# A change to a kernel

A Trainium2 kernel in raw Bass. Each change is traced through the code before it is run; then its result is given, and at the end why.

## The inputs

From the reference program:

~~~python
kernel_name = 'mk_hybrid_d1_jaxref_r8_9d45ff'
~~~

The reference program's inputs, by name, type and shape:

~~~text
L0_attn_a_x: float32 [8, 256, 128]
L0_attn_a_norm_scale: float32 [128]
L0_attn_a_in_w: float32 [128, 512]
L0_attn_a_in_b: float32 [512]
L0_attn_a_conv_w: float32 [4, 256]
L0_attn_a_conv_b: float32 [256]
L0_attn_a_xproj_w: float32 [256, 96]
L0_attn_a_dt_w: float32 [64, 256]
L0_attn_a_dt_b: float32 [256]
L0_attn_a_A_log: float32 [256, 16]
L0_attn_a_D: float32 [256]
L0_attn_a_out_w: float32 [256, 128]
L0_attn_a_out_b: float32 [128]
L0_attn_b_W_uv: float32 [128, 640]
L0_attn_b_b_uv: float32 [640]
L0_attn_b_gamma: float32 [2, 128]
L0_attn_b_beta: float32 [2, 128]
L0_attn_b_W_out: float32 [256, 128]
L0_attn_b_b_out: float32 [128]
L0_ffn_router_w: float32 [128, 8]
L0_ffn_w_gate: float32 [8, 128, 352]
L0_ffn_w_up: float32 [8, 128, 352]
L0_ffn_w_down: float32 [8, 352, 128]
~~~

## The kernel

This version passes the check below. Parts that the changes do not touch are left out, as marked.

~~~python
from contextlib import ExitStack
import concourse.bass as bass
from concourse import mybir
ALU = mybir.AluOpType
ACT = mybir.ActivationFunctionType
AX = mybir.AxisListType
F32 = mybir.dt.float32
F32R = mybir.dt.float32r
I32 = mybir.dt.int32
U32 = mybir.dt.uint32
P = 128
H = 128
T = 256
S = 8
NC = T // P
IT = 2
NS = 16
KC = 4
PAD = KC - 1
RK = 64
XP = 128
# ... lines 22 to 29 left out
NP = RP + NE
FILLS = 2 * NP + NE
NSUM = 2
NR0 = 3
NARROW = 1
ROWS = P
LOW = 32
HALF = 11 * P
COMB = NE * NC
NR = 4
NDA = 12
NST = 3
NCH = 3
CH = 4
EPS = 1e-5
# ... lines 45 to 56 stand in the diff
AT = {"second": 34.79, "norm": -4.82, "norm2": -0.41, "route": 0.77, "pair": 1.666, "down": 19.37, "expert": 1.526,
      "attend_norm": 0.93, "attend": 9.46, "attend_stretch": 1.443, "in": -145.26, "in_stretch": 1.709,
      "soft": -118.45, "early": -85.35, "early_step": 1.192, "late": -50.3, "late_step": 1.705, "scan": -77.19,
      "state": 4.201, "rows": 19.67, "dx": -5.39, "y0": -23.72, "m_out": -2.1, "m_gate": 3.1, "weights": -92.85}
PERIOD = 70.0
M_IN = {"m_stats": -1.8, "m_pow": -1.69, "m_nb": 0.04, "m_norm": 1.05, "m_turn": 1.91, "m_hi": 2.73, "m_lo": 3.18,
        "m_ph": 4.41, "m_pad": 5.67, "m_tap0": 6.43, "m_mul1": 5.59, "m_add1": 6.52, "m_mul2": 8.31, "m_add2": 8.69,
        "m_mul3": 8.7, "m_add3": 9, "m_h": 11.98, "m_xp": 13.65, "m_xe": 16.84, "bc_out": 21.18, "m_dt": 16.57, "m_bias": 6.0}
M_SOFT = {"m_abs": 7.44, "m_e": 9.01, "m_u": 9.7, "m_ln": 12.83, "m_v": 10.18, "m_pos": 12.47, "m_delta": 13.99}
M_GATE = {"m_pg": -2.62, "m_g": -1.21}
M_OUT = {"m_gate": 3.28, "m_out": 4.54, "m_res": 6.76}
NORM = {"n_stats": -0.39, "n_pow": 0.52, "n_nb": 2.24, "n_norm": 2.31, "n_turn": 3.82, "n_hi": 5.18, "n_lo": 4.61}
ROUTE = {"r_logits": -0.14, "r_top": 0.73, "r_index": 0.99, "r_th": 1.49, "r_w2": 1.94, "r_spread": 1.85,
         "r_weight": 2}
ATTEND = {"a_pb": -0.48, "a_b": -0.53, "a_qk": 0.98, "a_pu": 0.63, "a_u": 1.21, "a_sc": 1.77, "a_rl": 3.08,
          "a_sq": 3.73, "a_pv": 5.45, "a_v": 6.01, "a_av": 7.47, "a_ua": 9.31, "a_wo": 9.06, "a_x": 11.82, "a_bias": 5.0}
PAIR = {"gate": -0.06, "up": 1.07, "silu": 1.1, "inner": 2.04}
EXPERT = {"down": 0.81, "combine": 5.6}
EARLY = {"f1": [-2.9, -0.8, -0.1, 0.1], "f2": [1.8, 0.2, 0.3, 0.8, 0.8, 0.1, -1.0, -0.2],
         "scan": [0.6, -2.4, -1.9, -0.1], "state": [-0.065, 0.015, -0.017], "in": [-11.6, -1.1, -5.0, -0.2],
# ... lines 77 to 85 stand in the diff
         "m_lo": [0.1, -46.6, -0.3], "m_ph": [-4.4, -52.2, 1.3], "m_pad": [-0.2, -43.5, -0.8],
         "m_tap0": [0.8, -33.0, 0.1], "m_mul1": [0, -9.0, -0.0], "m_add1": [-6.5, -4.6, -1.5],
         "m_mul2": [-31.5, -2.77, -1.1], "m_add2": [-35.9, -3.0, -0.6], "m_mul3": [-3.1, 5.3, 0],
         "m_add3": [4.6, 8.8, 0], "m_h": [1.4, -0.1, 3.0], "m_xp": [-2.3, 8.7, 6.8], "m_xe": [-3.3, 7.2, -3.3],
         "bc_out": [-4.7, 4.8, -0.6], "m_dt": [5.5, 11.6, 3.3], "m_abs": [-4.7, -4.46, -12.3],
         "m_e": [0.1, -3.93, -5.4], "m_u": [0.5, -2.4, 1.7], "m_ln": [1.5, -5.2, 3.4], "m_v": [-7.1, 6.4, 1.4],
         "m_pos": [-1.5, 4.8, 0.5], "m_delta": [1.5, 9.2, -1.5], "m_gate": [0.2, 1.8, -1.1],
         "m_out": [0.1, 3.0, -0.3], "m_res": [-0.6, 0.1, 2.0], "m_dx": [-0.9, 2.9, 2.6], "m_y0": [5.8, 4.5, 7.8],
         "m_pg": [-65.8, 1.4, -2.3], "m_g": [37.4, -2.3, 0], "m_bias": [0, 0, 0]}
PACE = {
        "first": [-1.67, -3.17, -0.19, -1.68, -0.69, -0.75, -2.22, -0.11, -2.68, -3.12, -3.36, -4.47, -7.22, -6.73, -7.69, -10.14],
        "second": [0.18, 0.77, 0.96, -0.67, -0.43, 2.63, 1.52, 0.56, 1.46, 0.42, -0.22, 0.94, 0.2, -1.75, -2.32, 1.82],
        "third": [1.8, 0.2, 1.02, -0.62, -0.55, -0.5, -0.86, -0.36, -1.0, 3.38, 1.76, 1.27, -0.67, -0.75, -2.56, -2.6],
        "later": [0, 0.39, 2.32, 3.73, 1.82, 0.87, 2.31, 0.48, 0.47, -0.91, 0.48, 0.22, 0.63, -0.71, 0.51, -0.32]}
STATE = {"dbx": -2.07, "scan": -0.33, "mulC": 1.21, "sum": 4.35}
def start_of(s, which):
    last = s == S - 1
# ... lines 103 to 106 left out
QUEUE = sorted(((s, which) for s in range(S) for which in (1, 2)), key=lambda f: start_of(*f))
PLACE = {f: q for q, f in enumerate(QUEUE)}
def build_plan():
    plan = []
    def put(at, table, arg, stretch=1.0):
# ... lines 112 to 115 left out
    for q, (s, which) in enumerate(QUEUE):
# ... lines 117 to 121 left out
        for g in range(NE // GROUP):
            plan.append((at + AT["pair"] * (RP + g) + PAIR["inner"] + 0.2, "move", (q, g)))
        for e in range(NE):
            put(at + AT["down"] + AT["expert"] * e, EXPERT, (q, e))
        if which == 2:
            plan.append((at + AT["second"], "store", s))
    for s in range(S):
        f = PERIOD * s
        a = f + PERIOD if s < S - 1 else start_of(s - 1, 2)
# ... lines 131 to 134 left out
        scan = f + AT["scan"] + moved("scan", s)
        step = AT["state"] * (1 + moved("state", s))
        for n in range(NS):
# ... lines 138 to 143 left out
            plan.append((f + at, "decay", (s, n)))
            put(scan + step * n + PACE[("first", "second", "third", "later")[min(s, 3)]][n], STATE, (s, n))
        put(scan, {"m_dx": AT["dx"], "m_y0": AT["y0"]}, s)
        for c in range(NS // CH):
            plan.append((scan + step * (CH * c - 8) + AT["rows"], "rows", (s, c)))
        put(scan + step * NS + AT["m_out"], M_OUT, s)
        put(scan + AT["m_gate"], M_GATE, s)
    put(-PERIOD * 2 + AT["in"] - 60, {"setup": 0}, 0)
    put(AT["in"] + moved("in", 0), TAPS, 0)
    put(AT["in"] + moved("in", 0), WEIGHTS, 0)
    return [(name, arg) for _, name, arg in sorted(plan, key=lambda entry: entry[0])]
def norm_order(schedule):
    return {arg: l for l, arg in enumerate(arg for name, arg in schedule if name == "n_stats")}
# ... lines 157 to 162 left out
def build(nc, x, vecs, in_w, xproj_w, dt_w, out_w, gate_w, up_w, down_w, uv_w, wo_w, row_b, bias_rows, router_w, out):
    schedule = build_plan()
    norms = norm_order(schedule)
    with ExitStack() as ctx:
        def sb(name, shape, dt=F32):
            return ctx.enter_context(nc.sbuf_tensor(name, shape, dt))
# ... lines 169 to 172 left out
        bc = nc.dram_tensor("bc", (S, 2 * NS * T), F32).ap()
# ... lines 174 to 178 left out
        bias = sb("bias", [P, 2, H])
# ... lines 180 to 189 left out
        xpw = sb("xpw", [P, IT, XP])
        dtw = sb("dtw", [RK + 1, IT * P])
        outw = sb("outw", [P, IT, H])
# ... lines 193 to 203 left out
        X = sb("X", [P, S, NC, H])
# ... lines 205 to 216 left out
        gact = sb("gact", [P, IT, T])
        xe = sb("xe", [P, T])
        sp_e = sb("sp_e", [P, IT, T])
        sp_u = sb("sp_u", [P, IT, T])
        sp_p = sb("sp_p", [P, IT, T])
        delta = sb("delta", [P, IT, T])
        rows_ring = sb("rows_ring", [P, NCH * CH * 2 * T])
        rowsbc = rows_ring[:].rearrange("p (r n k t) -> p r n k t", r=NCH, n=CH, k=2)
        dA = sb("dA", [P, NDA, IT, T])
        st = sb("st", [P, NST, IT, T])
        yacc = sb("yacc", [P, 2, IT, T])
        n_bn = sb("n_bn", [P, NC, 6])
# ... lines 229 to 235 stand in the diff
        top8 = sb("top8", [P, NC, 8])
        idx8 = sb("idx8", [P, NC, 8], U32)
        half = sb("half", [P, NC])
        dth = sb("dth", [P, NC])
        w2 = sb("w2", [P, NC, 2])
        spread_w = sb("spread_w", [P, NC, 2, NE])
        wts = sb("wts", [P, 2, NC, NE])
        sg = sb("sg", [P, 2, 2, T])
        inner_ring = sb("inner_ring", [P, NP * 2 * T])
        inner = inner_ring[:].rearrange("p (r b t) -> p r b t", r=NP, b=2)
        moved_rows = sb("moved_rows", [REM, NE // GROUP, T])
        at_base, at_q, at_k = sb("at_base", [P, T]), sb("at_q", [P, T]), sb("at_k", [P, T])
        at_uv = sb("at_uv", [P, 4 * T])
        at_u = at_uv[:, 0:2 * T].rearrange("p (a t) -> p a t", a=2)
        at_v = at_uv[:, 2 * T:].rearrange("p (a t) -> p a t", a=2)
        at_s = sb("at_s", [P, 2, T])
# ... lines 252 to 258 stand in the diff
        def states_in(u, n):
            return two(rot[1]) if u == 0 and n % 2 else dbxps
        def v(col, n=1):
            return vec[:, col:col + n]
        def place(q, k):
            if q < NARROW:
                return NR0, q * FILLS + k
            return NR, (q - NARROW) * FILLS + k
        def bank_of(q, k):
            banks, i = place(q, k)
            return rot[NR - banks + i % banks]
        def emptied(q, k):
# ... lines 271 to 274 left out
            else:
                i -= banks
            q, k = first + i // FILLS, i % FILLS
            if k >= 2 * NP:
                return s["f_x"], COMB * q + NC * (k - 2 * NP + 1)
            return s["f_in" if k % 2 else "f_sg"], q * NP + k // 2 + 1
        def each(a):
            return a.unsqueeze(3).broadcast_to([P, NC, 2, NE])
        def run_schedule(share):
            for name, arg in schedule:
                if name in share:
                    share[name](arg)
# ... lines 287 to 313 stand in the diff
                    sp.dma_start(down[0:rows, :, k, :],
                                 down_w[:, k * P:k * P + rows, :].rearrange("e p h -> p e h")).then_inc(s["d_down"], 16)
            def bc_out(u):
                sp.wait_ge(s["m_xe"], u + 1)
                sp.dma_start(bc[u].rearrange("(r t) -> r t", t=T), xe[96:128, :]).then_inc(s["d_bc"], 16)
            def rows(arg):
                u, c = arg
                g = u * (NS // CH) + c
                if c == 0:
                    sp.wait_ge(s["d_bc"], 16 * (u + 1))
# ... lines 324 to 329 stand in the diff
                dst = rows_ring[:, (g % NCH) * CH * 2 * T:(g % NCH + 1) * CH * 2 * T]
                sp.dma_start(dst, src).then_inc(d_row[g % NCH], 16)
            def move(arg):
                q, g = arg
                if q:
                    sp.wait_ge(s["f_dn"], NE * (q - 1) + GROUP * (g + 1))
                for k in range(GROUP - 1):
                    r = g * (GROUP - 1) + k
                    if k == 0 or r % 2 == 0:
                        sp.wait_ge(s["f_in"], NP * q + r // 2 + 1)
                    sp.dma_start(moved_rows[32 * k:32 * (k + 1), g, :], inner[REM:P, r // 2, r % 2, :]).then_inc(s[f"d_mv{g}"], 16)
            def store(k):
# ... lines 342 to 349 stand in the diff
        def _(pool):
            def setup(_):
                nc.gpsimd.memset(ident[:], 0.0).then_inc(s["w_zero"], 1)
                pool.wait_ge(s["w_zero"], 1)
                nc.gpsimd.affine_select(out=ident[:], in_=ident[:], compare_op=ALU.not_equal, fill=1.0, base=0,
                                        pattern=[[-1, P]], channel_multiplier=1).then_inc(s["w_const"], 1)
                nc.gpsimd.memset(neghalf[:], -0.5).then_inc(s["w_zero"], 1)
                nc.gpsimd.memset(one_at[:], 0.0).then_inc(s["w_zero"], 1)
                nc.gpsimd.iota(iota_i[:], pattern=[[1, NE]], base=0, channel_multiplier=0).then_inc(s["w_iota"], 1)
                pool.wait_ge(s["w_zero"], 3)
                nc.gpsimd.affine_select(out=one_at[:], in_=one_at[:], compare_op=ALU.not_equal, fill=1.0, base=-RK,
                                        pattern=[[0, 1]], channel_multiplier=1).then_inc(s["w_msk"], 1)
# ... lines 362 to 364 left out
            def n_pow(arg):
                l = norms[arg]
                pool.wait_ge(s["n_var"], l + 1)
                if l:
                    pool.wait_ge(s["n_xm"], l)
                nc.gpsimd.tensor_tensor(n_r[:], n_ve[:, :, 0], neghalf[:], ALU.pow).then_inc(s["n_rstd"], 1)
            def m_bias(u):
                if u == 0:
                    pool.wait_ge(s["d_bias"], 16)
                pool.wait_ge(s["m_xm"], u + 1)
                nc.gpsimd.tensor_tensor(X[:, u], X[:, u], bias[:, 0:1, :].broadcast_to([P, NC, H]), ALU.add).then_inc(s["m_bs"], 1)
            def a_bias(a):
                pool.wait_ge(s["n_xm"], norms["a", a] + 1)
                nc.gpsimd.tensor_tensor(X[:, a], X[:, a], bias[:, 1:2, :].broadcast_to([P, NC, H]), ALU.add).then_inc(s["a_bs"], 1)
            def r_weight(q):
                pool.wait_ge(s["r_w2"], q + 1)
                pool.wait_ge(s["r_sp"], q + 1)
                nc.gpsimd.tensor_tensor(spread_w[:], spread_w[:], each(w2[:]), ALU.mult).then_inc(s["r_pw"], 1)
                pool.wait_ge(s["r_pw"], q + 1)
                if q > 1:
                    pool.wait_ge(s["f_x"], COMB * (q - 1))
                nc.gpsimd.tensor_tensor(wts[:, q % 2], spread_w[:, :, 0], spread_w[:, :, 1], ALU.add).then_inc(s["r_w"], 1)
            def conv_product(k):
                def product(u):
# ... lines 389 to 395 left out
                    nc.gpsimd.tensor_tensor(tap[:], xpad[:, :, k:k + T], w, ALU.mult).then_inc(s["m_tap"], 1)
# ... lines 397 to 406 left out
            def m_delta(u):
# ... lines 408 to 410 left out
                pool.wait_ge(s["m_ln"], u + 1)
# ... lines 412 to 414 left out
            def mulC(arg):
# ... lines 416 to 418 left out
                row = rowsbc[:, (i // CH) % NCH, n % CH, 1:2, :].broadcast_to([P, IT, T])
                nc.gpsimd.tensor_tensor(st[:, i % NST], st[:, i % NST], row, ALU.mult).then_inc(s["m_p"], 1)
            def sum_states(arg):
# ... lines 422 to 426 left out
                if n == 0:
                    pool.wait_ge(s["m_y0"], u + 1)
# ... lines 429 to 431 left out
            def m_gate(u):
# ... lines 433 to 436 left out
                nc.gpsimd.tensor_tensor(yacc[:, u % 2], yacc[:, u % 2], gact[:], ALU.mult).then_inc(s["m_yg"], 1)
            run_schedule({"setup": setup, "m_pow": m_pow, "n_pow": n_pow, "r_weight": r_weight, "m_bias": m_bias, "a_bias": a_bias, "m_mul1": conv_product(1), "m_add1": conv_sum(1),
                          "m_mul2": conv_product(2), "m_add2": conv_sum(2), "m_mul3": conv_product(3), "m_add3": conv_sum(3), "m_delta": m_delta, "mulC": mulC,
                          "sum": sum_states, "m_gate": m_gate})
        @block.scalar
        def _(act):
# ... lines 443 to 448 left out
            def setup(_):
                table("exp")
                act.wait_ge(s["d_vecs"], 16)
                nc.scalar.activation(A[:].rearrange("p a n -> p (a n)"), v(V_ALOG, IT * NS), ACT.Exp).then_inc(s["w_A"], 1)
            def split_in(_):
                act.wait_ge(s["d_inw"], 16)
                nc.scalar.copy(inw_hi[:], in_raw).then_inc(s["w_inhi"], 1)
            def split_rows(_):
                act.wait_ge(s["d_rowb"], 32)
                act.wait_ge(s["w_edge"], 1)
                nc.scalar.copy(rowb[0:1, :], rowb_raw[0:1, :])
                nc.scalar.copy(rowb[LOW:LOW + 1, :], rowb_raw[LOW:LOW + 1, :]).then_inc(s["w_bhi"], 1)
            def split_gate(k):
                def part(_):
                    act.wait_ge(s["d_gate"], 16)
                    half = slice(k * HALF, (k + 1) * HALF)
                    nc.scalar.copy(gate_hi[:, half], gate_raw[:, half]).then_inc(s["w_gh"], 1)
                return part
            def split_up(k):
                def part(_):
                    act.wait_ge(s["d_up"], 16)
                    half = slice(k * HALF, (k + 1) * HALF)
                    nc.scalar.copy(up_hi[:, half], up_raw[:, half]).then_inc(s["w_uh"], 1)
                return part
            def split_uv(_):
                act.wait_ge(s["d_rw"], 16)
                nc.scalar.copy(rw_hi, rw_raw[:]).then_inc(s["w_vh"], 1)
                act.wait_ge(s["d_uv"], 16)
                nc.scalar.copy(uv_hi[:], uv_raw).then_inc(s["w_vh"], 1)
            def m_norm(u):
# ... lines 479 to 481 left out
                for c in range(NC):
                    ins = nc.scalar.activation(m_xn[:, c, :], X[:, u, c, :], ACT.Identity, bias=m_b[:, c, 0:1],
                                               scale=m_r[:, c:c + 1])
                ins.then_inc(s["m_xm"], 1)
            def m_hi(u):
# ... lines 487 to 489 left out
                nc.scalar.activation(m_xhi[:], mamba(u)[:, 0:T], ACT.Copy, scale=v(V_NS)).then_inc(s["m_hi"], 1)
            def m_pad(u):
                act.wait_ge(s["m_ph"], u + 1)
                if u == 0:
                    act.wait_ge(s["w_edge"], 1)
                elif u == 1:
# ... lines 496 to 498 left out
                for it in range(IT):
                    ins = nc.scalar.activation(xpad[:, it, PAD:], two(mamba(u))[:, it], ACT.Identity, bias=v(V_INB + it))
                ins.then_inc(s["m_pad"], 1)
            def m_tap0(u):
# ... lines 503 to 505 left out
                for it in range(IT):
                    ins = nc.scalar.activation(conv[:, it], xpad[:, it, 0:T], ACT.Identity, bias=v(V_CB + it),
                                               scale=v(V_CW + it * KC))
                ins.then_inc(s["m_tap0"], 1)
            def m_h(u):
# ... lines 511 to 515 left out
                if u:
                    act.wait_ge(s["m_dx"], u)
                    act.wait_ge(s["m_y0"], u)
                    act.wait_ge(s["m_xp"], u)
                nc.scalar.activation(h[:], conv[:], ACT.Silu).then_inc(s["m_h"], 1)
            def m_g(u):
# ... lines 522 to 525 left out
                for it in range(IT):
                    ins = nc.scalar.activation(gact[:, it], two(mambaps if u else rot[3])[:, it], ACT.Silu, bias=v(V_INB + IT + it))
                ins.then_inc(s["m_g"], 1)
            def m_xe(u):
                act.wait_ge(s["m_xp"], u + 1)
# ... lines 531 to 535 left out
                nc.scalar.activation(xe[:], mamba(u)[:, 0:T], ACT.Identity, bias=one_at[:]).then_inc(s["m_xe"], 1)
# ... lines 537 to 542 left out
            def m_e(u):
                table("exp")
                act.wait_ge(s["m_abs"], u + 1)
                nc.scalar.activation(sp_e[:], sp_e[:], ACT.Exp, scale=-1.0).then_inc(s["m_e"], 1)
            def m_u(u):
                act.wait_ge(s["m_e"], u + 1)
                nc.scalar.activation(sp_u[:], sp_e[:], ACT.Copy, bias=1.0).then_inc(s["m_u"], 1)
            def m_ln(u):
                table("exp")
                act.wait_ge(s["m_u"], u + 1)
                act.wait_ge(s["m_v"], u + 1)
                nc.scalar.activation(sp_e[:], sp_u[:], ACT.Ln).then_inc(s["m_ln"], 1)
            def m_y0(u):
# ... lines 556 to 558 left out
                for it in range(IT):
                    ins = nc.scalar.activation(yacc[:, u % 2, it], h[:, it], ACT.Copy, scale=v(V_D + it))
                ins.then_inc(s["m_y0"], 1)
            def decay(arg):
                u, n = arg
                i = u * NS + n
                table("exp")
                act.wait_ge(s["m_delta"], u + 1)
                if i == 0:
                    act.wait_ge(s["w_A"], 2)
                    act.wait_ge(s["w_edge"], 1)
                if i >= NDA:
                    act.wait_ge(s["m_scan"], i - NDA + 1)
# ... lines 572 to 587 stand in the diff
                kind, k = arg
                act.wait_ge(s["n_xt"], l + 1)
                if kind == "q" and k >= 2:
                    act.wait_ge(s["f_U"], NP * (k - 1))
                    act.wait_ge(s["r_lg"], k - 1)
                elif kind == "a" and k:
                    act.wait_ge(s["a_pv"], k)
                nc.scalar.copy(xhi[k % 2 if kind == "q" else "A"][:], chainps[:, 0:T]).then_inc(s["n_hi"], 1)
            def r_th(q):
                table("silu")
                act.wait_ge(s["r_top"], NC * (q + 1))
                nc.scalar.activation(half[:], top8[:, :, 1], ACT.Copy, scale=-0.5).then_inc(s["r_half"], 1)
                act.wait_ge(s["r_half"], q + 1)
                for c in range(NC):
                    ins = nc.scalar.activation(dth[:, c:c + 1], top8[:, c, 0:1], ACT.Tanh, bias=half[:, c:c + 1], scale=0.5)
                ins.then_inc(s["r_th"], 1)
            def r_w2(q):
                act.wait_ge(s["r_th"], q + 1)
                if q:
                    act.wait_ge(s["r_w"], q)
                nc.scalar.activation(w2[:, :, 0], dth[:], ACT.Copy, bias=0.5, scale=0.5)
                nc.scalar.activation(w2[:, :, 1], dth[:], ACT.Copy, bias=0.5, scale=-0.5).then_inc(s["r_w2"], 1)
# ... lines 610 to 617 left out
            def a_b(a):
                table("silu")
                act.wait_ge(s["a_pb"], a + 1)
                nc.scalar.activation(at_base[:], chainps[:, 0:T], ACT.Silu, bias=v(V_UVB + 2)).then_inc(s["a_b"], 1)
            def a_qk(a):
# ... lines 623 to 627 left out
                nc.scalar.activation(at_q[:], at_base[:], ACT.Identity, bias=qvec[:, 1:2], scale=qvec[:, 0:1])
                nc.scalar.activation(at_k[:], at_base[:], ACT.Identity, bias=v(V_BETA + 1),
                                     scale=v(V_GAMMA + 1)).then_inc(s["a_qk"], 1)
            def a_u(a):
                table("silu")
                act.wait_ge(s["a_pu"], a + 1)
                if a:
                    act.wait_ge(s["a_wo"], a)
                for k in range(2):
                    ins = nc.scalar.activation(at_u[:, k], two(chainps)[:, k], ACT.Silu, bias=v(V_UVB + k))
                ins.then_inc(s["a_u"], 1)
            def a_v(a):
                table("silu")
                act.wait_ge(s["a_pv"], a + 1)
                if a:
                    act.wait_ge(s["a_av"], a)
                nc.scalar.activation(at_v[:], two(chainps), ACT.Silu).then_inc(s["a_v"], 1)
            def a_rl(a):
# ... lines 646 to 653 stand in the diff
                nc.scalar.activation(at_s[:], at_s[:], ACT.Square).then_inc(s["a_sq"], 1)
# ... lines 655 to 661 stand in the diff
        def _(dve):
            chain = [0]
            def mark(ins):
                chain[0] += 1
                ins.then_inc(s["v_chain"], 1)
                return chain[0]
            def link():
                dve.wait_ge(s["v_chain"], chain[0])
            def setup(_):
                mark(nc.vector.memset(ones_rows[:].bitcast(F32), 0.0))
                nc.vector.memset(zeros[:], 0.0).then_inc(s["w_zeros"], 1)
                nc.vector.memset(rowb[:].bitcast(F32), 0.0)
                link()
                for k in (0, LOW):
# ... lines 676 to 678 left out
            def split_in(_):
# ... lines 680 to 683 left out
                nc.vector.tensor_scalar(a, a, -1.0, None, ALU.mult).then_inc(s["w_A"], 1)
            def lo_rows(_):
                dve.wait_ge(s["w_bhi"], 1)
                nc.vector.tensor_tensor(rowb[LOW:LOW + 1, :], rowb_raw[LOW:LOW + 1, :],
                                        rowb[LOW:LOW + 1, :].bitcast(F32), ALU.subtract).then_inc(s["w_blo"], 1)
                dve.wait_ge(s["w_iota"], 1)
                nc.vector.tensor_copy(iota8[:], iota_i[:]).then_inc(s["w_io8"], 1)
                mark(nc.vector.tensor_scalar(qvec[:, 0:1], v(V_GAMMA), 1.0 / T, None, ALU.mult))
                nc.vector.tensor_scalar(qvec[:, 1:2], v(V_BETA), 1.0 / T, None, ALU.mult).then_inc(s["w_q"], 1)
            def split_gate(k):
                def part(_):
                    dve.wait_ge(s["w_gh"], k + 1)
                    half = slice(k * HALF, (k + 1) * HALF)
                    nc.vector.tensor_tensor(gate_lo[:, half], gate_raw[:, half], gate_hi[:, half].bitcast(F32),
                                            ALU.subtract).then_inc(s["w_gl"], 1)
                return part
            def split_up(k):
                def part(_):
                    dve.wait_ge(s["w_uh"], k + 1)
                    half = slice(k * HALF, (k + 1) * HALF)
                    nc.vector.tensor_tensor(up_lo[:, half], up_raw[:, half], up_hi[:, half].bitcast(F32),
                                            ALU.subtract).then_inc(s["w_ul"], 1)
                return part
            def split_uv(_):
                dve.wait_ge(s["w_vh"], 1)
                nc.vector.tensor_tensor(rw_lo, rw_raw[:], rw_hi.bitcast(F32), ALU.subtract).then_inc(s["w_vl"], 1)
                dve.wait_ge(s["w_vh"], 2)
                nc.vector.tensor_tensor(uv_lo[:], uv_raw, uv_hi[:].bitcast(F32), ALU.subtract).then_inc(s["w_vl"], 1)
            def pairs(column):
                return column.broadcast_to([P, NC, 2])
            def norm_stats(u, bn, mv):
                for c in range(NC):
                    mark(nc.vector.bn_stats(bn[:, c, :], X[:, u, c, :]))
                link()
                for c in range(NC):
                    mark(nc.vector.bn_aggr(mv[:, c, :], bn[:, c, :]))
                link()
            def m_stats(u):
# ... lines 722 to 729 stand in the diff
                                        ALU.mult, ALU.add).then_inc(s["m_var"], 1)
            def m_nb(u):
                dve.wait_ge(s["m_rstd"], u + 1)
                nc.vector.scalar_tensor_tensor(out=m_b[:], in0=pairs(m_mv[:, :, 0:1]), scalar=-1.0,
                                               in1=pairs(m_r[:].unsqueeze(2)), op0=ALU.mult, op1=ALU.mult).then_inc(s["m_nb"], 1)
            def m_lo(u):
                dve.wait_ge(s["m_hi"], u + 1)
                nc.vector.scalar_tensor_tensor(out=m_xlo[:], in0=mamba(u)[:, 0:T], scalar=v(V_NS),
                                               in1=m_xhi[:].bitcast(F32), op0=ALU.mult,
                                               op1=ALU.subtract).then_inc(s["m_lo"], 1)
            def m_conv(u):
                if u:
                    return
                dve.wait_ge(s["m_tap0"], 1)
                for k in range(1, KC):
                    for it in range(IT):
                        ins = nc.vector.scalar_tensor_tensor(out=conv[:, it], in0=xpad[:, it, k:k + T],
                                                             scalar=v(V_CW + it * KC + k), in1=conv[:, it],
                                                             op0=ALU.mult, op1=ALU.add)
# ... lines 749 to 753 left out
            def m_v(u):
                dve.wait_ge(s["m_e"], u + 1)
                nc.vector.scalar_tensor_tensor(out=two(mamba(u)), in0=two(mamba(u)), scalar=0.0, in1=sp_e[:], op0=ALU.max,
                                               op1=ALU.add).then_inc(s["m_v"], 1)
            def m_pos(u):
                dve.wait_ge(s["m_v"], u + 1)
                dve.wait_ge(s["m_u"], u + 1)
                nc.vector.scalar_tensor_tensor(out=sp_p[:], in0=sp_u[:], scalar=-1.0, in1=two(mamba(u)), op0=ALU.add,
                                               op1=ALU.subtract).then_inc(s["m_pos"], 1)
            def m_delta(u):
# ... lines 764 to 766 left out
                dve.wait_ge(s["m_ln"], 1)
                nc.vector.tensor_tensor(delta[:], sp_e[:], sp_p[:], ALU.subtract).then_inc(s["m_delta"], 1)
            def m_dx(u):
# ... lines 770 to 772 left out
                nc.vector.tensor_tensor(dxps, delta[:], h[:], ALU.mult).then_inc(s["m_dx"], 1)
            def dbx(arg):
# ... lines 775 to 778 left out
                dve.wait_ge(d_row[g % NCH], 16 * (g // NCH + 1))
                if u:
                    dve.wait_ge(s["m_scan"], i)
                elif n > 1:
                    dve.wait_ge(s["m_scan"], n - 1)
                row = rowsbc[:, g % NCH, n % CH, 0:1, :].broadcast_to([P, IT, T])
                nc.vector.tensor_tensor(states_in(u, n), dxps, row, ALU.mult).then_inc(s["m_dbx"], 1)
            def scan(arg):
# ... lines 787 to 797 left out
                nc.vector.tensor_tensor_scan(out=st[:, i % NST].rearrange(flat), data0=dA[:, i % NDA].rearrange(flat),
                                             data1=states_in(u, n).rearrange(flat), initial=0.0, op0=ALU.mult,
                                             op1=ALU.add).then_inc(s["m_scan"], 1)
            def m_gate(u):
# ... lines 802 to 804 left out
                dve.wait_ge(s["m_g"], u + 1)
                nc.vector.tensor_tensor(yacc[:, u % 2], two(rot[0]), gact[:], ALU.mult).then_inc(s["m_yg"], 1)
            def m_res(u):
                dve.wait_ge(s["m_out"], u + 1)
                dve.wait_ge(s["m_bs"], u + 1)
                nc.vector.tensor_tensor(X[:, u], X[:, u], two(mambaps[:, 0:T]), ALU.add).then_inc(s["m_x1"], 1)
            def n_stats(arg):
                kind, k = arg
                u = k if kind == "a" else QUEUE[k][0]
                if kind == "a":
                    dve.wait_ge(s["f_x"], COMB * (PLACE[u, 1] + 1))
                elif QUEUE[k][1] == 1:
# ... lines 817 to 829 stand in the diff
                dve.wait_ge(s["n_hi"], norms[arg] + 1)
                nc.vector.tensor_tensor(xlo[key][:], chainps[:, 0:T], xhi[key][:].bitcast(F32),
                                        ALU.subtract).then_inc(s["n_lo"], 1)
            parts = chainps[:, T:T + 2 * NC * NE].rearrange("p (c k e) -> p c e k", c=NC, k=2)
            logit = chainps[:, T + 2 * NC * NE:T + 3 * NC * NE].rearrange("p (c e) -> p c e", c=NC)
            def logits(c):
                return logit[:, c]
            def r_top(q):
                dve.wait_ge(s["r_lg"], q + 1)
                mark(nc.vector.tensor_reduce(logit, parts, AX.X, ALU.add))
                link()
                if q:
                    dve.wait_ge(s["r_th"], q)
                for c in range(NC):
                    nc.vector.max(top8[:, c, :], logits(c)).then_inc(s["r_top"], 1)
            def r_index(q):
                for c in range(NC):
                    dve.wait_ge(s["r_top"], NC * q + c + 1)
                    nc.vector.max_index(idx8[:, c, :], top8[:, c, :], logits(c)).then_inc(s["r_dd"], 1)
            def r_spread(q):
                dve.wait_ge(s["r_dd"], NC * (q + 1))
                if q == 0:
                    dve.wait_ge(s["w_io8"], 1)
                else:
                    dve.wait_ge(s["r_w"], q)
                expert = iota8[:].unsqueeze(1).unsqueeze(1).broadcast_to([P, NC, 2, NE])
                nc.vector.tensor_tensor(spread_w[:], expert, each(idx8[:, :, 0:2]), ALU.is_equal).then_inc(s["r_sp"], 1)
            def inner_step(arg):
# ... lines 858 to 863 left out
                nc.vector.tensor_tensor(inner[:, j], sg[:, k % 2], two(bank_of(q, 2 * j + 1)), ALU.mult).then_inc(s["f_in"], 1)
            def combine(arg):
                q, e = arg
                u, _ = QUEUE[q]
                dve.wait_ge(s["f_dn"], NE * q + e + 1)
                if e == 0:
                    dve.wait_ge(s["r_w"], q + 1)
                for c in range(NC):
                    i = COMB * q + NC * e + c
                    if e:
                        dve.wait_ge(s["f_x"], i - 1)
                    part = bank_of(q, 2 * NP + e)[:, c * H:(c + 1) * H]
                    nc.vector.scalar_tensor_tensor(out=X[:, u, c, :], in0=part, scalar=wts[:, q % 2, c, e:e + 1],
                                                   in1=X[:, u, c, :], op0=ALU.mult, op1=ALU.add).then_inc(s["f_x"], 1)
            def a_ua(a):
                dve.wait_ge(s["a_av"], a + 1)
                dve.wait_ge(s["a_u"], a + 1)
                nc.vector.tensor_tensor(at_u[:], at_u[:], two(chainps), ALU.mult).then_inc(s["a_ua"], 1)
            def a_x(a):
                dve.wait_ge(s["a_wo"], a + 1)
                dve.wait_ge(s["a_bs"], a + 1)
                nc.vector.tensor_tensor(X[:, a], X[:, a], two(chainps[:, 0:T]), ALU.add).then_inc(s["a_x"], 1)
# ... lines 886 to 892 stand in the diff
        def _(pe):
            reader = {"chain": None, "mamba": None, "second": None}
            def free(bank):
                if reader[bank]:
                    sem, value = reader[bank]
                    pe.wait_ge(s[sem], value)
            def transposes(bank, src):
                for c in range(NC):
                    ins = nc.tensor.transpose(bank[:, c * P:(c + 1) * P], src[:, c * P:(c + 1) * P], ident[:])
                return ins
            def three(bank, w, xv, start=True, stop=True):
                nc.tensor.matmul(bank, w[0], xv[0], start=start, stop=False)
# ... lines 905 to 908 left out
            def warm(bank, count):
                for _ in range(count):
                    nc.tensor.matmul(bank[:, 0:P], ident[:], ident[:], start=True, stop=True)
            def add_zeros(bank, count):
                for _ in range(count):
                    nc.tensor.matmul(bank[0:P // 2, 0:P], zeros[:], ident[:], start=False, stop=False)
            def m_turn(u):
                if u == 0:
                    pe.wait_ge(s["w_const"], 1)
                    warm(chainps, WARM["m_turn"])
# ... lines 919 to 922 left out
            def project(u, bank, first_tile, sem):
# ... lines 924 to 928 left out
                ins.then_inc(s[sem], 1)
            def m_ph(u):
                if u == 0:
                    warm(chainps, WARM["m_ph"])
                free(bank_name(u))
                project(u, mamba(u), 0, "m_ph")
# ... lines 935 to 944 left out
            def m_xp(u):
                if u == 0:
                    warm(chainps, WARM["m_xp"])
                    pe.wait_ge(s["d_xpw"], 16)
                free(bank_name(u))
                pe.wait_ge(s["m_h"], u + 1)
                for it in range(IT):
                    ins = nc.tensor.matmul(mamba(u)[:, 0:T], xpw[:, it, :], h[:, it], start=it == 0, stop=it == IT - 1)
                ins.then_inc(s["m_xp"], 1)
                reader[bank_name(u)] = ("m_xe", u + 1)
            def m_dt(u):
                if u == 0:
                    pe.wait_ge(s["d_dtw"], 16)
                free(bank_name(u))
                for it in range(IT):
                    ins = nc.tensor.matmul(two(mamba(u))[:, it], dtw[:, it * P:(it + 1) * P], xe[0:RK + 1, :],
# ... lines 961 to 963 left out
            def m_out(u):
                if u == 0:
                    pe.wait_ge(s["d_outw"], 16)
                free("mamba")
                pe.wait_ge(s["m_yg"], u + 1)
                for c in range(NC):
                    bank = mambaps[:, c * H:(c + 1) * H]
                    for it in range(IT):
                        ins = nc.tensor.matmul(bank, yacc[:, u % 2, it, c * P:(c + 1) * P], outw[:, it, :], start=it == 0,
                                               stop=it == IT - 1)
                ins.then_inc(s["m_out"], 1)
                if u < NSUM:
                    warm(rot[0] if u else chainps, WARM["out"])
                reader["mamba"] = ("m_x1", u + 1)
            def n_turn(arg):
                l = norms[arg]
                free("chain")
                pe.wait_ge(s["n_xm"], l + 1)
                transposes(chainps, n_xn[:].rearrange("p c h -> p (c h)")).then_inc(s["n_xt"], 1)
                reader["chain"] = ("n_lo", l + 1)
            def r_logits(q):
# ... lines 985 to 992 left out
                ins.then_inc(s["r_lg"], 1)
                reader["chain"] = ("r_dd", NC * (q + 1))
            def sum_states(arg):
# ... lines 996 to 1001 left out
                if n == 0:
                    pe.wait_ge(s["w_zeros"], 1)
                    pe.wait_ge(s["m_y0"], u + 1)
                    nc.tensor.matmul(two(rot[0]), ident[:], yacc[:, u % 2], start=True, stop=False)
                if n > NS // 2:
                    add_zeros(rot[0], WARM["sum"])
# ... lines 1008 to 1015 left out
            def gate(arg):
# ... lines 1017 to 1020 left out
                elif q == 0 and 2 * j < NR0:
                    pe.wait_ge(s["m_g"], 1)
                elif q == NARROW and j == 0:
                    pe.wait_ge(s["m_yg"], NSUM)
                else:
                    sem, value = emptied(q, 2 * j)
                    pe.wait_ge(sem, value)
                if j == 0:
                    pe.wait_ge(s["n_lo"], norms["q", q] + 1)
                products(bank_of(q, 2 * j), (gate_hi, gate_lo), q, j).then_inc(s["f_G"], 1)
            def up(arg):
# ... lines 1032 to 1035 left out
                else:
                    sem, value = emptied(q, 2 * j + 1)
                    pe.wait_ge(sem, value)
                products(bank_of(q, 2 * j + 1), (up_hi, up_lo), q, j).then_inc(s["f_U"], 1)
            def lower(arg):
                q, e = arg
                if q == 0 and e == 0:
                    pe.wait_ge(s["d_down"], 16 * NB)
                sem, value = emptied(q, 2 * NP + e)
                pe.wait_ge(sem, value)
# ... lines 1046 to 1049 left out
                for c in range(NC):
                    for n, (pair, half, rows) in enumerate(down_tiles(e)):
                        cols = slice(c * P, (c + 1) * P)
                        act_in = moved_rows[0:rows, half, cols] if pair is None else inner[0:rows, pair, half, cols]
                        ins = nc.tensor.matmul(bank_of(q, 2 * NP + e)[:, c * H:(c + 1) * H], act_in, down[0:rows, e, n, :],
# ... lines 1055 to 1072 left out
            def a_pv(a):
                free("chain")
                if a == 0:
                    pe.wait_ge(s["w_blo"], 1)
# ... lines 1077 to 1090 left out
            def a_av(a):
                free("chain")
                pe.wait_ge(s["a_sq"], a + 1)
                for k in range(2):
                    for c in range(NC):
                        ins = nc.tensor.matmul(two(chainps)[:, k], at_v[:, c, k * P:(k + 1) * P], at_s[:, c],
# ... lines 1097 to 1099 left out
            def a_wo(a):
                free("chain")
                if a == 0:
                    pe.wait_ge(s["d_wo"], 16)
# ... lines 1104 to 1109 left out
            run_schedule({"m_turn": m_turn, "m_ph": m_ph, "m_pg": m_pg, "m_xp": m_xp, "m_dt": m_dt, "sum": sum_states, "m_out": m_out,
                          "n_turn": n_turn, "r_logits": r_logits, "gate": gate, "up": up, "down": lower, "a_pb": a_pb,
                          "a_pu": a_pu, "a_pv": a_pv, "a_sc": a_sc, "a_av": a_av, "a_wo": a_wo})
def kernel(**inputs):
# ... lines 1114 to 1128 left out
    xproj = w[a + "xproj_w"].reshape(IT, P, RK + 2 * NS)
    xproj_w = np.zeros((P, IT, XP), np.float32)
    xproj_w[:, :, 0:RK] = xproj[:, :, 0:RK].transpose(1, 0, 2)
    xproj_w[:, :, 96:128:2] = xproj[:, :, RK:RK + NS].transpose(1, 0, 2)
    xproj_w[:, :, 97:128:2] = xproj[:, :, RK + NS:].transpose(1, 0, 2)
    def tiles(weights):
        w3 = weights.transpose(1, 0, 2)
        parts = [w3[:, e, 0:2 * P] for e in range(NE)]
        for g in range(0, NE, GROUP):
            for k in range(GROUP - 1):
                parts += [w3[:, g + k, 2 * P:], w3[:, g + GROUP - 1, 2 * P + 32 * k:2 * P + 32 * (k + 1)]]
        return np.concatenate(parts, axis=1)
    row_b = np.tile(uv_b[2 * P:4 * P], 2).reshape(1, -1)
    bias_rows = np.concatenate([w[a + "out_b"], w[b + "b_out"]]).reshape(1, -1)
    laid = {
# ... lines 1144 to 1146 left out
        "xproj_w": xproj_w,
        "dt_w": np.concatenate([w[a + "dt_w"], w[a + "dt_b"].reshape(1, -1)], axis=0),
        "out_w": w[a + "out_w"].reshape(IT, P, H).transpose(1, 0, 2),
        "gate_w": tiles(w[f + "w_gate"]),
        "up_w": tiles(w[f + "w_up"]),
# ... lines 1152 to 1155 left out
        "bias_rows": bias_rows,
# ... lines 1157 to 1167 left out
~~~

## The check

Each version is built for the chip and then run in the instruction-level simulator with its race detector on. The run must end, and the outputs must be finite and agree with the reference within bounds. A version can fail by a data race, a semaphore race, a deadlock, NaN or inf, wrong values, a read of memory that it has not written, or a refusal by the build. The simulator fills memory that was never written with NaN and refuses most reads of bytes that still belong to an earlier tile.

## Change 1, to the kernel above

~~~diff
--- before.py
+++ after.py
@@ -45,12 +45,12 @@
 RMS_EPS = 1e-6
 V_NS, V_INB, V_CW, V_CB, V_ALOG, V_D, V_UVB, V_GAMMA, V_BETA, V_END = 0, 1, 5, 13, 15, 47, 49, 52, 54, 56
 SEMS = """
- d_mv0 d_mv1 d_vecs d_x0 d_x1 d_xs d_inw d_xpw d_dtw d_outw d_rowb d_bias d_gate d_up d_down d_uv d_wo d_rw
+ d_mv0 d_mv1 d_vecs d_x0 d_xs d_inw d_xpw d_dtw d_outw d_rowb d_bias d_gate d_up d_down d_uv d_wo d_rw
  d_bc d_r0 d_r1 d_r2 d_out
  w_zero w_zeros w_const w_iota w_io8 w_msk w_edge w_A w_inhi w_inlo w_q w_bhi w_blo w_gh w_gl w_uh w_ul w_vh w_vl v_chain
  m_var m_rstd m_nb m_xm m_xt m_hi m_lo m_ph m_pad m_tap0 m_tap m_sum m_conv0 m_h m_xp m_xe m_dt m_abs m_e m_u m_ln m_v m_pos m_delta m_dx m_y0
  m_pg m_g m_dA m_dbx m_scan m_p m_ysum m_yacc m_yg m_out m_bs m_x1
- n_var n_rstd n_nb n_xm n_xt n_hi n_lo r_lg r_top r_dd r_half r_th r_sp r_pw r_w2 r_w
+ n_var n_rstd n_neg n_xc n_xm n_xt n_hi n_lo r_lg r_top r_dd r_half r_th r_sp r_pw r_w2 r_w
  f_G f_U f_sg f_in f_dn f_x
  a_pb a_b a_qk a_pu a_u a_pv a_v a_sc a_rl a_sq a_av a_ua a_wo a_bs a_x
 """.split()
@@ -77,9 +77,9 @@
          "soft": [-6.6, 7.8, 2.8, 2.0], "early": [-9.8, -6.6, -5.6, 0.6], "late": [-19.2, 7.0, 2.3, 0.9],
          "attend": [1.6, -2.0, -0.8, -2.4, -1.6, -1.5, -0.8, 1.5]}
 TAPS = {"split_in": -14.04, "lo_in": 2.72, "split_rows": 43.71, "lo_rows": 46.83, "h_table": 3.55}
-WARM = {"m_turn": 8, "m_ph": 2, "m_xp": 22, "sum": 2, "out": 6}
+WARM = {"m_turn": 8, "m_ph": 2, "m_xp": 16, "sum": 2, "out": 6}
 WEIGHTS = {"split_gate0": 17.8, "split_gate1": 17.85, "lo_gate0": 19.81, "lo_gate1": 22.15, "split_up0": 37.75,
-           "split_up1": 64.87, "split_uv": 75.62, "load_x": 80.0, "load_down": 90, "lo_up0": 143.91, "lo_up1": 148.91,
+           "split_up1": 64.87, "split_uv": 75.62, "load_down": 90, "lo_up0": 143.91, "lo_up1": 148.91,
            "lo_uv": 146.97}
 SHIFT = {"m_stats": [2.4, -68.2, -1.1], "m_pow": [-13.1, -63.5, -0.0], "m_nb": [2.0, -65.6, -0.1],
          "m_norm": [-11.5, -57.9, 1.4], "m_turn": [-28.1, -59.0, 1.3], "m_hi": [-1.5, -56.4, -0.0],
@@ -229,7 +229,7 @@
         n_mv = sb("n_mv", [P, NC, 2])
         n_ve = sb("n_ve", [P, NC, 2])
         n_r = sb("n_r", [P, NC])
-        n_b = sb("n_b", [P, NC, 2])
+        n_b = sb("n_b", [P, NC])
         n_xn = sb("n_xn", [P, NC, H])
         xhi = {k: sb(f"xhi_{k}", [P, T], F32R) for k in (0, 1, "A")}
         xlo = {k: sb(f"xlo_{k}", [P, T], F32R) for k in (0, 1, "A")}
@@ -252,7 +252,7 @@
         gate_raw, up_raw = inner_ring[:, 0:FW], inner_ring[:, FW:2 * FW]
         uv_raw = at_uv[:, 0:640]
         in_raw = rows_ring[:, 0:2 * IT * P]
-        rowb_raw = at_s[0:LOW + 1].rearrange("p a t -> p (a t)")
+        rowb_raw = rows_ring[0:LOW + 1, 4096:4096 + 4 * P]
         d_row = [s["d_r0"], s["d_r1"], s["d_r2"]]
         def mamba(u):
             return rot[2] if u == 1 else mambaps
@@ -287,27 +287,24 @@
         block = ctx.enter_context(nc.Block())
         @block.sync
         def _(sp):
-            def seq(k, n):
-                return x[k * T:(k + n) * T, :].rearrange("(s c p) h -> p (s c) h", c=NC, p=P)
-            def tiles(k, n):
-                return X[:, k:k + n].rearrange("p s c h -> p (s c) h")
             def setup(_):
+                def seq(k, n):
+                    return x[k * T:(k + n) * T, :].rearrange("(s c p) h -> p (s c) h", c=NC, p=P)
+                def tiles(k, n):
+                    return X[:, k:k + n].rearrange("p s c h -> p (s c) h")
                 sp.dma_start(tiles(0, 1), seq(0, 1)).then_inc(s["d_x0"], 16)
                 sp.dma_start(in_raw, in_w).then_inc(s["d_inw"], 16)
                 sp.dma_start(vec[:], vecs).then_inc(s["d_vecs"], 16)
-                sp.dma_start(gate_raw, gate_w).then_inc(s["d_gate"], 16)
-                sp.dma_start(xpw[:], xproj_w).then_inc(s["d_xpw"], 16)
-                sp.dma_start(dtw[:], dt_w).then_inc(s["d_dtw"], 16)
-                sp.dma_start(tiles(1, 1), seq(1, 1)).then_inc(s["d_x1"], 16)
-                sp.dma_start(up_raw, up_w).then_inc(s["d_up"], 16)
-                sp.dma_start(outw[:], out_w).then_inc(s["d_outw"], 16)
-                sp.dma_start(bias[:], bias_rows.rearrange("o (k h) -> (o k) h", k=2).partition_broadcast(P)).then_inc(s["d_bias"], 16)
+                for sem, dst, src in (("d_xpw", xpw[:], xproj_w), ("d_dtw", dtw[:], dt_w), ("d_outw", outw[:], out_w)):
+                    sp.dma_start(dst, src).then_inc(s[sem], 16)
                 for k in (0, LOW):
                     sp.dma_start(rowb_raw[k:k + 1, :], row_b).then_inc(s["d_rowb"], 16)
+                sp.dma_start(bias[:], bias_rows.rearrange("o (k h) -> (o k) h", k=2).partition_broadcast(P)).then_inc(s["d_bias"], 16)
+                sp.dma_start(tiles(1, S - 1), seq(1, S - 1)).then_inc(s["d_xs"], 16)
+                sp.dma_start(gate_raw, gate_w).then_inc(s["d_gate"], 16)
+                sp.dma_start(up_raw, up_w).then_inc(s["d_up"], 16)
                 for sem, dst, src in (("d_rw", rw_raw[:], router_w), ("d_uv", uv_raw, uv_w), ("d_wo", wo[:], wo_w)):
                     sp.dma_start(dst, src).then_inc(s[sem], 16)
-            def load_x(_):
-                sp.dma_start(tiles(2, S - 2), seq(2, S - 2)).then_inc(s["d_xs"], 16)
             def load_down(_):
                 for k in range(NB):
                     rows = min(P, FI - k * P)
@@ -324,6 +321,8 @@
                 if g < NCH:
                     if g == 0:
                         sp.wait_ge(s["w_inlo"], 1)
+                    elif g == NCH - 1:
+                        sp.wait_ge(s["w_blo"], 1)
                 else:
                     sp.wait_ge(s["m_p"], CH * (g - NCH + 1))
                 src = bc[u, c * CH * 2 * T:(c + 1) * CH * 2 * T].partition_broadcast(P)
@@ -342,8 +341,8 @@
                 sp.wait_ge(s["f_x"], COMB * (PLACE[k, 2] + 1))
                 rows_out = out[k * T:(k + 1) * T, :].rearrange("(c p) h -> p c h", p=P)
                 sp.dma_start(rows_out, X[:, k]).then_inc(s["d_out"], 16)
-            run_schedule({"setup": setup, "load_down": load_down, "load_x": load_x, "bc_out": bc_out, "rows": rows, "move": move, "store": store})
-            for sem in ("d_x1", "d_xs", "d_wo", "d_rw", "d_uv"):
+            run_schedule({"setup": setup, "load_down": load_down, "bc_out": bc_out, "rows": rows, "move": move, "store": store})
+            for sem in ("d_xs", "d_wo", "d_rw", "d_uv"):
                 sp.wait_ge(s[sem], 16)
             sp.wait_ge(s["d_out"], 16 * S)
         @block.gpsimd
@@ -572,16 +571,23 @@
                 for it in range(IT):
                     ins = nc.scalar.activation(dA[:, i % NDA, it, 1:], delta[:, it, 1:], ACT.Exp, scale=A[:, it, n:n + 1])
                 ins.then_inc(s["m_dA"], 1)
-            def n_norm(arg):
+            def n_nb(arg):
                 l = norms[arg]
                 kind, k = arg
                 u = k if kind == "a" else QUEUE[k][0]
-                act.wait_ge(s["n_nb"], l + 1)
+                act.wait_ge(s["n_var"], l + 1)
+                nc.scalar.activation(n_b[:], n_mv[:, :, 0], ACT.Copy, scale=-1.0).then_inc(s["n_neg"], 1)
+                act.wait_ge(s["n_neg"], l + 1)
                 if l:
                     act.wait_ge(s["n_xt"], l)
                 for c in range(NC):
-                    ins = nc.scalar.activation(n_xn[:, c, :], X[:, u, c, :], ACT.Identity, bias=n_b[:, c, 0:1],
-                                               scale=n_r[:, c:c + 1])
+                    nc.scalar.activation(n_xn[:, c, :], X[:, u, c, :], ACT.Identity, bias=n_b[:, c:c + 1]).then_inc(s["n_xc"], 1)
+            def n_norm(arg):
+                l = norms[arg]
+                act.wait_ge(s["n_rstd"], l + 1)
+                for c in range(NC):
+                    act.wait_ge(s["n_xc"], NC * l + c + 1)
+                    ins = nc.scalar.activation(n_xn[:, c, :], n_xn[:, c, :], ACT.Copy, scale=n_r[:, c:c + 1])
                 ins.then_inc(s["n_xm"], 1)
             def n_hi(arg):
                 l = norms[arg]
@@ -646,8 +652,6 @@
                 act.wait_ge(s["a_sc"], a + 1)
                 if a:
                     act.wait_ge(s["a_av"], a)
-                else:
-                    act.wait_ge(s["w_blo"], 1)
                 nc.scalar.activation(at_s[:], two(chainps), ACT.Relu).then_inc(s["a_rl"], 1)
             def a_sq(a):
                 act.wait_ge(s["a_rl"], a + 1)
@@ -655,7 +659,7 @@
             run_schedule({"setup": setup, "split_in": split_in, "split_rows": split_rows, "h_table": lambda _: table("silu"), "split_gate0": split_gate(0), "split_gate1": split_gate(1),
                           "split_uv": split_uv, "split_up0": split_up(0), "split_up1": split_up(1),
                           "m_norm": m_norm, "m_hi": m_hi, "m_pad": m_pad, "m_tap0": m_tap0, "m_h": m_h, "m_g": m_g, "m_xe": m_xe, "m_abs": m_abs,
-                          "m_e": m_e, "m_u": m_u, "m_ln": m_ln, "m_y0": m_y0, "decay": decay, "n_norm": n_norm,
+                          "m_e": m_e, "m_u": m_u, "m_ln": m_ln, "m_y0": m_y0, "decay": decay, "n_nb": n_nb, "n_norm": n_norm,
                           "n_hi": n_hi, "r_th": r_th, "r_w2": r_w2, "silu": silu, "a_b": a_b, "a_qk": a_qk, "a_u": a_u,
                           "a_v": a_v, "a_rl": a_rl, "a_sq": a_sq})
         @block.vector
@@ -722,8 +726,6 @@
                 if u == 0:
                     dve.wait_ge(s["d_x0"], 16)
                 elif u == 1:
-                    dve.wait_ge(s["d_x1"], 16)
-                elif u == 2:
                     dve.wait_ge(s["d_xs"], 16)
                 norm_stats(u, m_bn, m_mv)
                 nc.vector.tensor_scalar(m_ve[:], pairs(m_mv[:, :, 1:2]), 1.0 + RMS_EPS, RMS_EPS * EPS,
@@ -817,13 +819,10 @@
                     dve.wait_ge(s["m_x1"], u + 1)
                 else:
                     dve.wait_ge(s["a_x"], u + 1)
+                if norms[arg]:
+                    dve.wait_ge(s["n_neg"], norms[arg])
                 norm_stats(u, n_bn, n_mv)
                 nc.vector.tensor_scalar(n_ve[:], pairs(n_mv[:, :, 1:2]), EPS, None, ALU.add).then_inc(s["n_var"], 1)
-            def n_nb(arg):
-                l = norms[arg]
-                dve.wait_ge(s["n_rstd"], l + 1)
-                nc.vector.scalar_tensor_tensor(out=n_b[:], in0=pairs(n_mv[:, :, 0:1]), scalar=-1.0,
-                                               in1=pairs(n_r[:].unsqueeze(2)), op0=ALU.mult, op1=ALU.mult).then_inc(s["n_nb"], 1)
             def n_lo(arg):
                 kind, k = arg
                 key = k % 2 if kind == "q" else "A"
@@ -886,7 +885,7 @@
             run_schedule({"setup": setup, "lo_in": split_in, "lo_rows": lo_rows, "lo_gate0": split_gate(0), "lo_gate1": split_gate(1),
                           "lo_uv": split_uv, "lo_up0": split_up(0), "lo_up1": split_up(1), "m_gate": m_gate,
                           "m_stats": m_stats, "m_nb": m_nb, "m_lo": m_lo, "m_mul1": m_conv, "m_v": m_v, "m_pos": m_pos, "m_delta": m_delta, "m_dx": m_dx,
-                          "dbx": dbx, "scan": scan, "m_res": m_res, "n_stats": n_stats, "n_nb": n_nb, "n_lo": n_lo,
+                          "dbx": dbx, "scan": scan, "m_res": m_res, "n_stats": n_stats, "n_lo": n_lo,
                           "r_top": r_top, "r_index": r_index, "r_spread": r_spread,
                           "inner": inner_step, "combine": combine, "a_ua": a_ua, "a_x": a_x})
         @block.tensor
~~~

### Trace

**Step 1. Hunks in order.**
- SEMS: `d_x1` and `n_nb` go; `n_neg` and `n_xc` come.
- WARM: `m_xp` 22 to 16. WEIGHTS: `load_x` goes.
- `n_b` becomes [P, NC].
- `rowb_raw` moves from `at_s` to `rows_ring[0:33, 4096:4608]`.
- SP setup: loads are reordered; X sequences 1..7 come in one DMA on `d_xs`.
- `rows`: g == 2 waits `w_blo`. The tail drops `d_x1`.
- ACT: a new `n_nb` (negated mean, then centring); `n_norm` now scales `n_xn` in place. `a_rl` loses its `w_blo` wait.
- DVE: `m_stats` u == 1 waits `d_xs`; `n_stats` waits `n_neg`; `n_nb` goes.

**Step 2. Names.** `d_x1` was used in setup, `m_stats` and the tail, and all three uses are gone. `s["n_nb"]` was used in the old `n_nb` and `n_norm`, both rewritten. The schedule entry "n_nb" stays in NORM at 2.24 and is now in ACT's share. `load_x` leaves both the table and the share. `seq` and `tiles` are used only inside setup.

**Step 3. `rowb_raw` space.** `rows_ring` has 3·4·2·256 = 6144 columns. Ring slot 2 is 4096..6143, so 4096..4607 lies in it. `in_raw` is columns 0..511, in slot 0, so it is disjoint. `row_b` is 256 values tiled twice = 512, which matches the width. The DMAs write rows 0 and 32, and the copies read just those after `d_rowb` ≥ 32. Start partitions 0 and 32 match those of `rowb`.

**Step 4. Can the row broadcast overwrite `rowb_raw` early?** g = 0 writes 0..2047 and g = 1 writes 2048..4095; neither touches it. g = 2 takes `elif g == NCH - 1: sp.wait_ge(s["w_blo"], 1)`. `w_blo` follows the DVE read of row 32, and that follows `w_bhi`, set by the second ACT copy. The first ACT copy reads row 0 and carries no increment. The Trainium skill's PSUM page calls the ScalarE queue strict FIFO, and the code's many loops that increment only on their last activation use the same completion relation. g = 5 comes after g = 2 on SP and waits `m_p`. Closed.

**Step 5. Could that wait hang?** `lo_rows` sits near −145.26 + 46.83 = −98.4, and `rows` (0,2) near −77.19 + 19.67 = −57.5, plus small shifts. `lo_rows` needs `w_bhi` from `split_rows` near −101.5, which needs the setup DMAs, issued first on SP, and `w_edge`. None of those needs rows (0,2). No cycle.

**Step 6. `at_s` without the wait.** Its first writer is now `a_rl`, with no raw data beneath. PE still takes `w_blo` in `a_pv` before using `rowb`. The removed wait guarded only the old alias.

**Step 7. X loads.** `tiles(1, 7)` covers sequences 1..7; `tiles(0, 1)` covers 0. `m_stats(1)` waits for the full 16 on `d_xs`, and `m_stats(2)` onward follow it on DVE. ACT and Pool reach X[:, u] through `m_var`, `m_rstd` and `m_xm`. Only one DMA uses `d_xs`, so no partial count is mixed in. Gate, up, uv and the other weights keep their own semaphores and destinations; order matters only to time.

**Step 8. New `n_nb`, first trip, l = 0.** `n_var` ≥ 1 follows `bn_aggr` through `link()`, so `n_mv` is written. ACT writes `n_b` = −mean and increments `n_neg` to 1, then waits for it before `n_b` is read as a bias. That handles the stale pointer operand which the Vector engine page warns of for back-to-back producers. Two activations write X − mean into `n_xn`, `n_xc` = 2. `n_norm` waits `n_rstd` ≥ 1 and `n_xc` ≥ 1, then ≥ 2, before the in-place scaling. The result is (x − mean)·rstd, algebraically the same as before.

**Step 9. Middle and last trips.** At l = 5, `n_xn` is rewritten only after `n_xt` ≥ 5, so PE has read norm 4. `n_b` was read by the centring of l = 4, and `n_norm(4)` waited `n_xc` ≥ 10. At the last norm, 16 + 8 = 24 norms in all, l = 23: `n_xc` is awaited at 47 and 48. Counts agree with NC = 2 increments per norm.

**Step 10. X readers.** `n_var` already orders DVE's last X writes before ACT's centring. `a_bias` changes X[:, a] after `n_xm` ≥ l+1, later than the `n_xc` waits, so the read is over.

**Step 11. Removed DVE wait `n_rstd`.** It kept the next `n_stats` from overwriting `n_mv` and `n_ve`. `n_mv` is now read by ACT, and `n_stats(l)` waits `n_neg` ≥ l. Is `n_ve`, read by Pool's `n_pow(l−1)`, still covered? `n_neg` does not cover it. `n_lo(l−1)` on DVE waits `n_hi` ≥ l, then back through `n_xt`, `n_xm` and `n_rstd` ≥ l, so it covers `n_ve` if it precedes `n_stats(l)`.

**Step 12. Does `n_lo` precede?** Unstretched, `n_lo` is at +4.61 and the next `n_stats` at −0.39, so norms must be at least 5.0 apart. A queue norm at −4.82 and an attention norm at +0.93 are 5.75 apart: `n_lo` at −0.21, `n_stats` at +0.54. `norm2` = −0.41 against the same base as +0.93 would give 1.34, but then the old code's own `n_mv` would be overwritten before `n_nb` at 2.24, so that pairing cannot be in the passing schedule. The exact bases are in left-out lines, so a spacing between 2.63 and 5.0 is not excluded by print.

**Step 13. Waits and legality.** `n_nb` at 2.24 follows `n_stats` at −0.39 and the previous `n_turn`, so every new wait points back in the common schedule. `n_r` stays guarded by `n_xm` ≥ l in `n_pow`. Copy with a [P,1] scale is already used by `m_hi`; Identity with a pointer bias by `m_pad`. All operands are fp32 in SBUF. `warm` with 16 matmuls only writes scratch before the bank's next start.

**Step 14. Weighing.** No certain fault appears. The riskiest access is DVE's rewrite of `n_ve`, closed by `dve.wait_ge(s["n_hi"], norms[arg] + 1)` in the preceding `n_lo` wherever the norm spacing holds. A race there is the remaining doubt; a pass is the forecast.

Verdict before the run: it passes the check (chance of passing: 83 in 100).

### Result

The version failed with a data race.

~~~text
RaceCondition: Single-core race (core 0)
WRITE(n_ve) without proper synchronization with prior op READ(n_ve) which is Pool instruction #119, but this WRITE is only synchronized with Pool instructions through #117.
Prior Instruction I-637 :  PL TensorTensor wait:S[n_xm]>=4 out=[dt.float32@n_r_set:[[2, 128], [1, 2]]] in=[dt.float32@n_ve_set:[[4, 128], [2, 2]], dt.float32@neghalf_set:[[2, 128], [1, 2]]] op=AluOpType.pow  update:S[n_rstd]++1
Current Instruction I-4194 : DVE TensorScalarPtr wait:S[v_chain]>=53 out=[dt.float32@n_ve_set:[[4, 128], [1, 4]]] in=[dt.float32@n_mv_set+1:[[4, 128], [2, 2], [0, 2]], 0.00001] op0=AluOpType.add reverse0=False op1=AluOpType.bypass reverse1=False apply_transpose=False is_tensor_scalar_addr=False is_scalar_tensor_tensor=False is_tensor_tensor_scan=False negate_second_output=False  update:S[n_var]++1
~~~

## Trying a fix

Steps 11 and 12 found it. I-637, Pool's fifth `n_pow`, reads `n_ve`; I-4194 in the next `n_stats` rewrites it, ordered only through Pool #117, short of #119. Removing DVE's `n_nb` took away its `n_rstd` wait; `n_neg` covers only `n_mv`. The rewrite itself must wait for `n_rstd`.

~~~diff
--- before.py
+++ after.py
@@ -822,4 +822,5 @@
                 if norms[arg]:
                     dve.wait_ge(s["n_neg"], norms[arg])
+                    dve.wait_ge(s["n_rstd"], norms[arg])
                 norm_stats(u, n_bn, n_mv)
                 nc.vector.tensor_scalar(n_ve[:], pairs(n_mv[:, :, 1:2]), EPS, None, ALU.add).then_inc(s["n_var"], 1)
~~~

For norm l the wait asks for l increments of `n_rstd`, so `n_pow` of norm l-1 has read `n_ve` before the rewrite. The next increment needs `n_var` from this same `n_stats`, so no uncounted increment races. The old `n_nb` made the same wait earlier on DVE, so a deadlock is unlikely. The main doubt is a second fault that this race hid, perhaps in the moved `rowb_raw` or the split normalisation. Chance of passing: 88 in 100.

The patched version passed the check.

The check passes, so the run confirms that the missing `n_rstd` wait was the fault, and the check reported no second one in this run; the patched version was not run on a chip. It is a cure: the rewrite now waits for its reader. Placed before `norm_stats`, it also holds back `bn_stats` and `bn_aggr`, which do not touch `n_ve`. The centring stays on ACT.

## Why change 1 failed

The rule is that a buffer may be rewritten only after each reader on another engine is known to be done; the check's message reports a breach of it, and the Trainium skill's overview calls unsynchronised concurrent access a real hazard. Before the change, DVE's own `n_nb` waited for Pool's result. A chip could be harmed: Pool may lag in its queue while DVE rewrites, giving one norm the next one's variance (not run).

The trace in hindsight. Step 11 found the exact hazard: "`n_neg` does not cover it". Step 12 then let it go on spacings built from assumed bases and unstretched offsets, although it admitted that a spacing between 2.63 and 5.0 was not excluded. By those offsets, that is the interval where the old `n_nb` still precedes the next `n_stats` but `n_lo` does not. Step 14 turned this conditional order into the closing line.

The print gave two signs. The diff deletes the only printed direct DVE wait on `n_rstd`. It also adds an `n_neg` wait, which would be redundant if `n_lo` of the previous norm always came first, since `n_hi` already implies `n_neg` through ACT's order and `n_xm`. The exact schedule positions are in left-out lines, but an open hazard of this kind should have weighed towards a failure.

Step 11 also says that the removed wait kept `n_mv`. Before the change the printed readers of `n_mv` were all on DVE, so DVE's own `link()` wait between `bn_stats` and `bn_aggr` kept it; of the two buffers, the wait protected `n_ve`.

To carry over. When a block leaves an engine, list every buffer that its waits protected there, here `n_ve`, and every buffer whose reader moved with it, here `n_mv`. Then find, for each reader, a wait that orders it before the overwrite. A later instruction may stand in for a deleted wait only if its place before the overwrite is established.
